# A change to a kernel

A Trainium2 kernel in raw Bass. Each change is traced through the code before it is run; then its result is given, and at the end why.

## The inputs

From the reference program:

~~~python
kernel_name = 'mk_audio_tower_d2_tok_audfeat1024_r4_3ebbc2'
~~~

The reference program's inputs, by name, type and shape:

~~~text
x: float32 [64, 375, 256]
L0_tok_conv_w: float32 [256, 256, 2]
L0_tok_conv_b: float32 [256]
L0_tok_ln_gamma: float32 [256]
L0_tok_ln_beta: float32 [256]
L0_attn_qkv_proj: float32 [768, 256]
L0_attn_qkv_bias: float32 [768]
L0_attn_out_proj: float32 [256, 256]
L0_attn_out_bias: float32 [256]
L0_ffn_w_gate: float32 [704, 256]
L0_ffn_w_up: float32 [704, 256]
L0_ffn_w_down: float32 [256, 704]
L1_attn_omega: float32 [64, 64]
L1_attn_wq: float32 [1024, 256]
L1_attn_wk: float32 [1024, 256]
L1_attn_wv: float32 [1024, 256]
L1_attn_wo: float32 [256, 1024]
L1_attn_bo: float32 [256]
L1_ffn_ln_gamma: float32 [256]
L1_ffn_ln_beta: float32 [256]
L1_ffn_fc1_q: int32 [256, 1024]
L1_ffn_fc1_scales: float32 [2, 1024]
L1_ffn_fc1_bias: float32 [1024]
L1_ffn_fc2_q: int32 [1024, 256]
L1_ffn_fc2_scales: float32 [8, 256]
L1_ffn_fc2_bias: float32 [256]
~~~

## The kernel

This version passes the check below. Parts that the changes do not touch are left out, as marked.

~~~python
import numpy as np
from contextlib import ExitStack
import concourse.bass as bass
from concourse import mybir
fp32 = mybir.dt.float32
fp32r = mybir.dt.float32r
int32 = mybir.dt.int32
ALU = mybir.AluOpType
ACT = mybir.ActivationFunctionType
AX = mybir.AxisListType
BATCH, SEQ, DM = 64, 375, 256
TOK = (SEQ + 1) // 2
EPS = 1e-5
KC = DM // 128
# ... lines 15 to 47 left out
def wait_for(eng, sem, count, last, per=1):
# ... lines 49 to 59 left out
    def wait(self):
        self.eng.wait_ge(self.sem, self.base + self.n)
# ... lines 62 to 104 left out
def layer0(nc, x, conv_w, conv_b, tok_g, tok_b, qkv_w, q_b, k_b, v_b, out_w, out_b, gate_w, up_w, down_w,
           h2_dram, ident, eps, exponent, w1, w1_loaded, wq, wk, wv, wo):
    with ExitStack() as ctx:
        def sb(name, shape, dt=fp32):
            return ctx.enter_context(nc.sbuf_tensor(name, shape, dt))
        def sem(name):
            return ctx.enter_context(nc.semaphore(name))
        conv_sb = sb("conv_sb", [128, 2 * KC, DM])
        q_sb, k_sb, v_sb = (sb(n, [128, KC, DM]) for n in ("q_sb", "k_sb", "v_sb"))
# ... lines 114 to 128 left out
        kT = sb("kT", [128, KC, 128])
# ... lines 130 to 156 left out
        gu = ctx.enter_context(nc.psum_tensor("gu", [128, 2, 512], fp32))
# ... lines 158 to 169 left out
        S = {n: sem(n) for n in (
            "stats_seen", "scores_seen", "rs0", "rs1", "rs2", "x_loaded0", "x_loaded1", "x_high", "x_low", "conv_done", "y_step", "ln0", "gb_step", "st1",
            "ln1_ready", "ln1_transposed", "ln1T_copied", "qk_done", "v_done", "qk_copied", "kblk_ready", "vblk_ready",
            "scores_done", "shift_step", "probs_ready", "p_transposed", "PT_copied", "pv_done", "att_step",
            "att_transposed", "attT_copied", "outproj_done", "h1_step", "h1b_ready", "ln2_ready", "xq_step", "xabs_ready", "xq_ready",
            "xq_transposed", "xqT_copied", "xqT_split", "gate_done", "up_done", "tanh_done", "hh_step", "hqa_step", "hv_ready", "habs_ready", "hqb_step",
            "hq_ready", "hq_transposed", "hqT_copied", "hqT_split", "down_done", "h2_ready", "h2_stored0", "h2_stored1")}
        QK, YS, H1S, ST1, HH, SHIFT, ATT = 2 * KC, 3, 3, 2, 4, 2, 2
# ... lines 178 to 180 left out
        def exists(t, lag):
            return not isinstance(t, int) or 0 <= t - lag < TILES
        def wait(eng, name, count, per=1):
            wait_for(eng, S[name], count, TILES, per)
        def wait_step(eng, name, tile, per, k):
            if isinstance(tile, int) and not 0 <= tile < TILES:
                wait(eng, name, tile + 1, per)
            else:
                eng.wait_ge(S[name], tile * per + k)
        def bank_free(eng, t, prior, others):
            for name, tile, per, k in prior + (others if isinstance(t, int) else []):
                wait_step(eng, name, tile, per, k)
        def wait_stored(eng, name, t, par):
            if not isinstance(t, int) or t >= 0:
                eng.wait_ge(S[f"{name}{par}"], t * 16 + (32 - 16 * par))
        def slots(eng, slot, weights):
            first = 6
            last = first + (TILES - first) // 2 * 2 - 4
            for t in range(first):
                weights(t)
                slot(t, t % 2)
            with nc.Fori(first, last, 2, engines=(eng.engine,), hint_back_edge=True) as t:
                slot(t, 0)
                slot(t + 1, 1)
            for t in range(last, TILES + 4):
                slot(t, t % 2)
        with nc.Block() as block:
            @block.sync
            def _(sp):
                def load(t, par):
                    wait(sp, "x_low", t - 1)
                    sp.dma_start(xT[par][:].rearrange("p c t -> p (c t)"), x[bass.ds(t * 128, 128), :])\
                        .then_inc(S[f"x_loaded{par}"], 16)
                def store(w, par):
                    wait(sp, "h2_ready", w + 1)
                    for j in range(2):
                        dst = h2_dram[:, bass.ds(2 * w + j, 1), :].rearrange("b a d -> b (a d)")
                        sp.dma_start(dst, h2[par][64 * j:64 * j + 64, :]).then_inc(S[f"h2_stored{par}"], 16)
                def k_blocks(t):
                    wait_step(sp, "qk_copied", t, QK, KC)
                    for j in range(4):
                        for r in range(2):
                            p = slice(64 * r + D0 * j, 64 * r + D0 * (j + 1))
                            sp.dma_start(kblk[p, :, j, :], kT[p, :, :]).then_inc(S["kblk_ready"], 16)
                def slot(t, par):
                    if exists(t, -1):
                        load(t + 1, 1 - par)
                    if exists(t, 4):
                        store(t - 4, par)
                    if exists(t, 0):
                        k_blocks(t)
                def weights(t):
                    if t == 0:
                        sp.dma_start(conv_sb[:], conv_w.rearrange("(c p) n -> p c n", p=128)).then_inc(wconv, 16)
                        load(0, 0)
                        for n, src in (("gate", gate_w), ("up", up_w)):
                            rows = 128 * (GROUPS - 1)
                            sp.dma_start(wraw[n][:, 0:GROUPS - 1, :], src[0:rows, :].rearrange("(j p) k -> p j k", p=128))\
                                .then_inc(W[n]["loaded"], 16)
                            sp.dma_start(wraw[n][0:LAST, GROUPS - 1, :], src[rows:F0, :]).then_inc(W[n]["loaded"], 16)
                            if n == "gate":
                                for dst, v in ((convb_bc, conv_b), (tokg_bc, tok_g), (tokb_bc, tok_b)):
                                    sp.dma_start(dst[:], row_bc(v, 128)).then_inc(wsmall, 16)
                                for dst, v in ((qb_col, q_b), (kb_col, k_b), (vb_col, v_b)):
                                    sp.dma_start(dst[:], v).then_inc(wsmall, 16)
                                for dst, v in ((q_sb, qkv_w[0]), (k_sb, qkv_w[1]), (v_sb, qkv_w[2])):
                                    sp.dma_start(dst[:], v.rearrange("(c p) n -> p c n", p=128)).then_inc(wqkv, 16)
                                sp.dma_start(outw_sb[:], out_w.rearrange("(c p) n -> p c n", p=128)).then_inc(wout, 16)
                                sp.dma_start(outb_bc[:], row_bc(out_b, 128)).then_inc(wout, 16)
                        sp.dma_start(wraw["down"][:], down_w.rearrange("(c p) k -> p c k", p=128)).then_inc(W["down"]["loaded"], 16)
                        sp.wait_ge(vones, 9)
                    if t == 5:
                        for dst, v in (("wq_sb", wq), ("wk_sb", wk), ("wv_sb", wv), ("wo_sb", wo)):
                            sp.dma_start(w1[dst][:], v.rearrange("(c p) n -> p c n", p=128)).then_inc(w1_loaded, 16)
                slots(sp, slot, weights)
                for par in range(2):
                    wait_stored(sp, "h2_stored", TILES - 2 + (TILES + par) % 2, par)
            @block.tensor
            def _(pe):
                def transposes(dst, srcs, done):
                    for o, s in srcs:
                        w = s.shape[1]
# ... lines 263 to 269 stand in the diff
                            for c in range(KC):
                                last = pe.matmul(gu[64 * e:64 * e + 64, 1, 128 * n:128 * (n + 1)],
                                                 ln1T[:, c, 64 * n:64 * n + 64], v_sb[:, c, 128 * e:128 * (e + 1)],
                                                 start=c == 0, stop=c == KC - 1)
                    last.then_inc(S["v_done"], 1)
                def conv(t, par):
                    bank_free(pe, t, [("h2_ready", t - 5, 1, 1)], [("h1_step", t - 3, H1S, 1), ("y_step", t - 1, YS, 1)])
                    wait(pe, "x_low", t + 1)
                    for c in range(2 * KC):
                        last = product3(pe, cv[:, 0:DM], [x[:, c, :] for x in xTs], [w[:, c, :] for w in conv_w0],
                                        c == 0, c == 2 * KC - 1)
                    last.then_inc(S["conv_done"], 1)
                def xq_transpose(t):
                    bank_free(pe, t, [("ln1T_copied", t - 1, 1, 1)],
                              [("attT_copied", t - 3, 1, 1), ("xqT_split", t - 4, 1, 1)])
                    wait(pe, "xq_ready", t - 2)
                    transposes(tp, [(128 * c, xq[:, 128 * c:128 * (c + 1)]) for c in range(KC)], "xq_transposed")
                def scores(t):
                    if isinstance(t, int) and t == 1:
                        pe.wait_ge(wfold, 5 + KC)
                    if isinstance(t, int) and t == 2:
                        pe.wait_ge(wlow, 4)
                    wait(pe, "qk_copied", t, QK)
                    wait(pe, "kblk_ready", t, 16 * KB)
                    wait(pe, "att_step", t - 1, ATT)
                    pe.sem_inc(S["scores_seen"], 1)
                    for c in range(KC):
                        for r in range(2):
                            for n in range(2):
                                p = slice(64 * r, 64 * r + 64)
                                last = pe.matmul(sc[64 * n:64 * n + 64, r, 256 * c:256 * (c + 1)],
                                                 qT[p, c, 64 * n:64 * n + 64], kblk[p, c, :, 64 * n:64 * n + 64], start=True, stop=True)
                    last.then_inc(S["scores_done"], 1)
                def half_product(b, w, r, done):
                    for c in range(KC):
                        last = product3(pe, gu[:, b, 0:GW], [x[:, c, :] for x in xqT],
                                        [x[:, c, r * GW:(r + 1) * GW] for x in w], c == 0, c == KC - 1)
                    last.then_inc(S[done], 1)
                def gate(t, r):
                    if r == 0:
                        bank_free(pe, t, [("qk_copied", t - 1, QK, QK)], [("hh_step", t - 4, HH, 3)])
                        wait(pe, "xqT_split", t - 2)
                    else:
                        wait_step(pe, "hh_step", t - 3, HH, 1)
                    half_product(0, gate_w0, r, "gate_done")
                def up(t, r):
                    if r == 0:
                        bank_free(pe, t, [("vblk_ready", t - 1, 4, 4)], [("hh_step", t - 4, HH, HH)])
                    else:
                        wait_step(pe, "hh_step", t - 3, HH, 2)
                    half_product(1, up_w0, r, "up_done")
                def att_transpose(t):
                    bank_free(pe, t, [("xqT_split", t - 3, 1, 1)],
                              [("ln1T_copied", t - 1, 1, 1), ("attT_copied", t - 3, 1, 1)])
                    wait(pe, "att_step", t - 1, ATT)
                    av = att[:].rearrange("p h d -> p (h d)")
                    transposes(tp, [(128 * c, av[:, 128 * c:128 * (c + 1)]) for c in range(KC)], "att_transposed")
                def hq_transpose(t):
                    if isinstance(t, int) and t == 4:
                        pe.wait_ge(wlow, 4 + 4)
                    bank_free(pe, t, [("PT_copied", t - 2, 1, 1)], [("hqT_split", t - 5, 2, 2)])
                    wait(pe, "hq_ready", t - 3)
                    for f, (o, w) in enumerate(F0C):
                        last = pe.transpose(pt[0:w, f // 4, 128 * (f % 4):128 * (f % 4 + 1)], hq[:, o:o + w], ident[:])
                    last.then_inc(S["hq_transposed"], 1)
                def outproj(t):
                    bank_free(pe, t, [("y_step", t, YS, 1)], [("h2_ready", t - 5, 1, 1), ("h1_step", t - 3, H1S, 1)])
                    wait(pe, "attT_copied", t - 1)
                    for c in range(KC):
                        last = pe.matmul(cv[:, 0:DM], attT[:, c, :], outw_sb[:, c, :], start=c == 0, stop=c == KC - 1)
                    last.then_inc(S["outproj_done"], 1)
                def down(t):
                    bank_free(pe, t, [("h1_step", t - 2, H1S, 1)], [("y_step", t, YS, 1), ("h2_ready", t - 5, 1, 1)])
                    wait(pe, "hqT_split", t - 3, 2)
                    for f, (o, w) in enumerate(F0C):
                        last = product3(pe, cv[:, 0:DM], [x[0:w, f, :] for x in hqT], [x[0:w, f, :] for x in down_w0],
                                        f == 0, f == len(F0C) - 1)
                    last.then_inc(S["down_done"], 1)
                def ln1_transpose(t):
                    bank_free(pe, t, [("attT_copied", t - 2, 1, 1)],
                              [("xqT_split", t - 3, 1, 1), ("ln1T_copied", t - 1, 1, 1)])
                    wait(pe, "ln1_ready", t + 1)
                    transposes(tp, [(128 * c, ln1[:, 128 * c:128 * (c + 1)]) for c in range(KC)], "ln1_transposed")
                def p_transpose(t):
                    bank_free(pe, t, [("hqT_split", t - 4, 2, 2)], [("PT_copied", t - 2, 1, 1)])
                    wait(pe, "probs_ready", t)
                    for i in range(PAIRS):
                        last = pe.transpose(pt[:, i // 4, 128 * (i % 4):128 * (i % 4 + 1)],
                                            P[:, 2 * i:2 * i + 2, :], ident[:])
                    last.then_inc(S["p_transposed"], 1)
# ... lines 360 to 373 stand in the diff
                    for r in range(2):
                        for c in range(KC):
                            for m in range(2):
                                i = 4 * c + 2 * r + m
                                for n in range(2):
                                    last = pe.matmul(sc[64 * n:64 * n + 64, 0, VW * i:VW * (i + 1)],
                                                     PT[:, 4 * r + 2 * c + m, 64 * n:64 * n + 64], vblk[par][:, i, n, :],
                                                     start=True, stop=True)
                    last.then_inc(S["pv_done"], 1)
                def slot(t, par):
                    if exists(t, 0):
                        conv(t, par)
                    if exists(t, 1):
                        v_product(t)
                    if exists(t, 3):
                        xq_transpose(t)
                    if exists(t, 1):
                        scores(t)
                    if exists(t, 3):
                        gate(t, 0)
                    if exists(t, 2):
                        att_transpose(t)
                    if exists(t, 4):
                        hq_transpose(t)
                    if exists(t, 3):
                        up(t, 0)
                    if exists(t, 2):
                        outproj(t)
                    if exists(t, 3):
                        gate(t, 1)
                        up(t, 1)
                    if exists(t, 4):
                        down(t)
                    if exists(t, 0):
                        ln1_transpose(t)
                    if exists(t, 1):
                        p_transpose(t)
                    if exists(t, 0):
                        qk_product(t)
                    if exists(t, 1):
                        pv_product(t, 1 - par)
                def weight_rows(n, c, bank):
                    o = bank[:].rearrange("p a b -> p (a b)")
                    for j in range(GROUPS):
                        rows = 128 if j < GROUPS - 1 else LAST
                        last = pe.transpose(o[:, 128 * j:128 * j + rows], wraw[n][0:rows, j, 128 * c:128 * (c + 1)],
                                            ident[0:rows, 0:rows])
                    last.then_inc(wtrans, 1)
                def weights(t):
                    if t == 0:
                        pe.wait_ge(vones, 9)
                        pe.wait_ge(wconv_lo, 1)
                    if t == 1:
                        pe.wait_ge(wfold, 4 + KC)
                        pe.wait_ge(wout, 32)
                        for c in range(KC):
                            last = pe.matmul(sc[:, 0, 0:DM], vb_wide[:, c, :], outw_sb[:, c, :], start=c == 0,
                                             stop=c == KC - 1)
                        last.then_inc(vbias, 1)
                    if t == 2:
                        pe.wait_ge(W["gate"]["ready"], 1)
                        pe.wait_ge(S["PT_copied"], 1)
                        weight_rows("gate", 0, pt)
                        pe.wait_ge(S["att_step"], ATT)
                        weight_rows("gate", 1, sc)
                        pe.wait_ge(W["up"]["ready"], 1)
                        pe.wait_ge(wlow, 1)
                        weight_rows("up", 0, pt)
                        pe.wait_ge(wlow, 2)
                        weight_rows("up", 1, sc)
                    if t == 4:
                        pe.wait_ge(W["down"]["ready"], 1)
                        pe.wait_ge(S["PT_copied"], 3)
                        for c in range(KC):
                            if c == 1:
                                pe.wait_ge(wlow, 4 + 2)
                            o = pt[:].rearrange("p a b -> p (a b)")
                            for f, (b, w) in enumerate(F0C):
                                last = pe.transpose(o[0:w, 128 * f:128 * (f + 1)], wraw["down"][:, c, b:b + w], ident[:])
                            last.then_inc(wtrans, 1)
                slots(pe, slot, weights)
            @block.scalar
            def _(act):
                def copy(dst, src, done):
                    act.activation(dst, src, ACT.Copy).then_inc(S[done], 1)
# ... lines 459 to 472 stand in the diff
                    wait(act, "h2_ready", t - 4)
                    copy(h1b[par][:], h1[par][:], "h1b_ready")
                def v_copy(t, par):
                    wait(act, "v_done", t)
                    wait(act, "pv_done", t - 2)
                    for e in range(2):
                        p = slice(64 * e, 64 * e + 64)
                        for n in range(2):
                            c = e * (D0 + 1)
                            copy(vblk[par][p, :, n, c:c + D0],
                                 gu[p, 1, 128 * n:128 * (n + 1)].rearrange("p (i d) -> p i d", d=D0), "vblk_ready")
                def tanh(z, r):
                    wait_step(act, "gate_done", z, 2, r + 1)
                    if r == 0:
                        wait_step(act, "hh_step", z - 1, HH, 3)
                    else:
                        wait_step(act, "hh_step", z, HH, 1)
                    act.activation(tanh_g[:], gu[:, 0, 0:GW], ACT.Tanh, scale=0.5).then_inc(S["tanh_done"], 1)
                def att_copy(t):
                    wait(act, "att_transposed", t - 1)
                    wait(act, "outproj_done", t - 2)
                    copy(attT[:], tp[:, 0:256], "attT_copied")
                def exponentials(t):
                    wait(act, "shift_step", t, SHIFT)
                    act.activation(P[:], P[:], ACT.Exp, scale=SCALE0).then_inc(S["probs_ready"], 1)
                def hq_copy(t):
                    wait(act, "hq_transposed", t - 3)
                    wait(act, "down_done", t - 4)
                    copy(hqT[0][:, 0:5, :], pt[:].rearrange("p a b -> p (a b)")[:, 0:640].rearrange("p (f t) -> p f t", t=128),
                         "hqT_copied")
                    copy(hqT[0][0:64, 5, :], pt[0:64, 1, 128:256], "hqT_copied")
                def ln1_copy(t):
                    wait(act, "ln1_transposed", t + 1)
                    wait(act, "v_done", t)
                    copy(ln1T[:], tp[:, 0:256], "ln1T_copied")
                    if isinstance(t, int) and t == 0:
                        weight_magnitude("gate")
                def probs_copy(t):
                    wait(act, "p_transposed", t)
                    wait(act, "pv_done", t - 1)
                    copy(PT[:].rearrange("p i t -> p (i t)"), pt[:].rearrange("p a b -> p (a b)"), "PT_copied")
                def xq_magnitude(t):
                    wait_step(act, "xq_step", t - 2, XQ, XM)
                    magnitude(binade_x[:], ln2[:], "xabs_ready")
                def hq_magnitude(t):
                    wait(act, "hv_ready", t - 2)
                    wait(act, "hqb_step", t - 3, ROUND2_OPS)
                    magnitude(binade[:], hh[:], "habs_ready")
                def xq_copy(t):
                    wait(act, "xq_transposed", t - 2)
                    wait(act, "up_done", t - 3, 2)
                    copy(xqT[0][:], tp[:, 0:256].rearrange("p (c t) -> p c t", c=KC), "xqT_copied")
                def normalize(dst, src, k, done):
                    act.activation(dst, src, ACT.Identity, bias=nbias[:, k, :], scale=rstd[:, k, :]).then_inc(S[done], 1)
                def ln0_normalize(t):
                    wait(act, "rs0", t + 1, 4)
                    wait(act, "gb_step", t, 3)
                    wait(act, "ln1_ready", t)
                    normalize(h0[:], y0[:], 0, "ln0")
                def ln1_normalize(t):
                    wait(act, "rs1", t + 1, 4)
                    wait(act, "ln1_transposed", t)
                    normalize(ln1[:], h0[:], 1, "ln1_ready")
                def ln2_normalize(t, par):
                    wait(act, "rs2", t - 1, 4)
                    wait(act, "xq_step", t - 2, XQ)
                    normalize(ln2[:], h1[par][:], 2, "ln2_ready")
                def x_copy(t, par):
                    act.wait_ge(S[f"x_loaded{par}"], t * 8 + (16 - 8 * par))
                    wait(act, "conv_done", t)
                    copy(xTs[0][:], xT[par][:], "x_high")
                def slot(t, par):
                    if exists(t, 3):
                        xq_copy(t)
                    if exists(t, 1):
                        v_copy(t, 1 - par)
                    if exists(t, -1):
                        x_copy(t + 1, 1 - par)
                    if exists(t, 3):
                        tanh(t - 3, 0)
                    if exists(t, 2):
                        att_copy(t)
                    if exists(t, 0):
                        ln0_normalize(t)
                    if exists(t, 4):
                        hq_copy(t)
                    if exists(t, 1):
                        exponentials(t)
                    if exists(t, 3):
                        tanh(t - 3, 1)
                    if exists(t, 0):
                        ln1_normalize(t)
                    if exists(t, 2):
                        ln2_normalize(t, par)
                    if exists(t, 3):
                        h1_copy(t, 1 - par)
                    if exists(t, 0):
# ... lines 570 to 581 stand in the diff
                    act.activation(wmag[n][:], wflat[n], ACT.Abs, scale=SLOPE).then_inc(W[n]["abs"], 1)
                def weights(t):
                    if t == 0:
                        x_copy(0, 0)
                        act.wait_ge(wfold, 4)
                        act.activation(conv_w0[0][:], conv_sb[:], ACT.Copy).then_inc(wconv_hi, 1)
                        act.wait_ge(wsmall, 16 * 6)
                    if t == 1:
                        weight_magnitude("up")
                    if t == 2:
                        for n in range(2 * KC):
                            act.wait_ge(wtrans, n + 1)
                            bank = (pt, sc)[n % 2][:].rearrange("p a b -> p (a b)")
                            copy_weight((gate_w0, up_w0)[n // KC][0][:, n % KC, :], bank[:, 0:F0])
                    if t == 3:
                        weight_magnitude("down")
                    if t == 4:
                        for c in range(KC):
                            act.wait_ge(wtrans, 2 * KC + c + 1)
                            o = pt[:].rearrange("p a (f k) -> p (a f) k", k=128)
                            copy_weight(down_w0[0][:, 0:GROUPS - 1, 128 * c:128 * (c + 1)], o[:, 0:GROUPS - 1, :])
                            copy_weight(down_w0[0][0:LAST, GROUPS - 1, 128 * c:128 * (c + 1)], o[0:LAST, GROUPS - 1, :])
                def copy_weight(dst, src):
                    act.activation(dst, src, ACT.Copy).then_inc(whigh, 1)
                slots(act, slot, weights)
            @block.vector
            def _(dve):
                def row_statistics(st, k, src):
                    st.wait()
                    st.add(dve.bn_stats(stats[:, k, :], src))
                def row_moments(st, k):
                    st.wait_alone(S["stats_seen"])
                    st.add(dve.bn_aggr(moments[:, k, :], stats[:, k, :]))
                    st.end()
                def hq_round(z):
                    wait(dve, "habs_ready", z + 1)
                    wait(dve, "hq_transposed", z)
                    st = Steps(dve, S["hqb_step"], z, ROUND2_OPS)
                    fp4_round2(dve, st, hh[:], binade[:], hq[:])
                    st.end()
                def conv_read(t):
                    wait(dve, "conv_done", t + 1)
                    wait(dve, "ln0", t)
                    st = Steps(dve, S["y_step"], t, YS)
                    st.add(dve.tensor_tensor(y0[:], cv[:, 0:DM], convb_bc[:], ALU.add))
                    return st
                def score_blocks():
                    return sc[:].rearrange("p c (h k) -> p (c h) k", k=64)
                def score_max(y):
                    wait(dve, "scores_done", y + 1)
                    st = Steps(dve, S["shift_step"], y, SHIFT)
                    st.add(dve.tensor_reduce(rowmax[:], score_blocks(), AX.X, ALU.max))
                    return st
                def score_shift(y, st):
                    wait(dve, "p_transposed", y)
                    st.wait()
                    st.add(dve.tensor_tensor(P[:], score_blocks(), rowmax[:].unsqueeze(2).broadcast_to([128, H0, 64]),
                                             ALU.subtract))
                    st.end()
                def glu_gate(z, r):
                    wait_step(dve, "tanh_done", z, 2, r + 1)
                    if r == 0:
                        wait(dve, "hqb_step", z, ROUND2_OPS)
                    dve.scalar_tensor_tensor(hh[:, r * GW:(r + 1) * GW], tanh_g[:], 1.0, gu[:, 0, 0:GW], ALU.add, ALU.mult)\
                        .then_inc(S["hh_step"], 1)
                def glu_up(z, r):
                    g = hh[:, r * GW:(r + 1) * GW]
                    wait_step(dve, "up_done", z, 2, r + 1)
                    dve.wait_ge(S["hh_step"], z * HH + (2 * r + 1))
                    dve.tensor_tensor(g, g, gu[:, 1, 0:GW], ALU.mult).then_inc(S["hh_step"], 1)
                def hq_scales(z):
                    wait(dve, "hq_ready", z)
                    wait(dve, "hh_step", z + 1, HH)
                    st = Steps(dve, S["hqa_step"], z, SCALE_OPS)
                    fp4_scales(dve, st, hh[:], small, 128, F0, gain=2.0)
                    st.end()
                def h1_add(y, par):
                    wait(dve, "outproj_done", y + 1)
                    wait(dve, "gb_step", y + 1, 3)
                    wait(dve, "h1b_ready", y - 1)
# ... lines 662 to 885 left out
def layer1(nc, omega, bo, ln_g, ln_b, fc1_q, fc1_s, fc1_b, fc2_q, fc2_s, fc2_b, h2_dram, out, ident, eps, exponent,
           w1, w1_memory, w1_loaded):
    GCH = SLOTS * CH
    with ExitStack() as ctx:
        def sb(name, shape, dt=fp32):
            return ctx.enter_context(nc.sbuf_tensor(name, shape, dt))
        def split(name, shape):
            return sb(name + "_hi", shape, fp32r), sb(name + "_lo", shape, fp32r)
        def sem(name):
            return ctx.enter_context(nc.semaphore(name))
# ... lines 896 to 1012 left out
        S = {n: sem(n) for n in (
            "stats_seen", "scores_seen", "h2_loaded", "stat3", "rs3", "xn_ready", "h3_start", "xn_transposed", "xT_hi", "xT_lo",
            "v_done", "v_copied_dve", "v_copied_act", "qk_done", "qk_hi", "qk_lo", "sq_hi", "sq_lo", "proj_done",
# ... lines 1016 to 1023 left out
        def wait(eng, name, slot_count, per=1):
            wait_for(eng, S[name], slot_count, SLOTS, per)
# ... lines 1026 to 1059 left out
        with nc.Block() as block:
# ... lines 1061 to 1084 left out
            def _(pe):
                read = [[], []]
                def bank_free(i):
                    for name, count in read[i]:
                        pe.wait_ge(S[name], count)
                    read[i].clear()
                def c1_qk(s, c, g):
                    if c == 0:
                        wait(pe, "xT_lo", s + 1, KC)
                    for i, w in enumerate((wq, wk)):
                        bank_free(i)
# ... lines 1096 to 1098 left out
                        last.then_inc(S["qk_done"], 1)
# ... lines 1100 to 1156 left out
                def v_pair(s, j):
                    for q in range(QT):
                        if q % 2 == 0:
                            bank_free(q // 2)
# ... lines 1161 to 1167 left out
                def transpose_rows(src, done):
                    for k in range(KC):
                        bank_free(k)
# ... lines 1171 to 1173 left out
                def xn_transpose(s):
                    wait(pe, "xn_ready", s + 1, QT)
                    for k in range(KC):
                        bank_free(k)
# ... lines 1178 to 1187 left out
                def fc1(s, f):
                    if f == 0:
                        wait(pe, "hT_lo", s + 1, KC)
                    for k in range(KC):
                        bank_free(k)
# ... lines 1193 to 1196 left out
                def rows_product(s, lhs, w, j, done, added):
                    for q in range(QT):
                        if q % 2 == 0:
                            bank_free(q // 2)
# ... lines 1201 to 1234 left out
            def _(act):
                def copy(dst, src, done):
                    act.activation(dst, src, ACT.Copy).then_inc(S[done], 1)
                def ec1(g):
                    for i in range(2):
                        act.wait_ge(S["qk_done"], 2 * g + (i + 1))
# ... lines 1241 to 1270 left out
                def fc1(s, f):
# ... lines 1272 to 1275 left out
                    act.activation(pre[f % 2][:], A[:, 0, 0:NT], ACT.Identity, bias=fc1b[:, f:f + 1],
# ... lines 1277 to 1516 left out
~~~

## The check

Each version is built for the chip and then run in the instruction-level simulator with its race detector on. The run must end, and the outputs must be finite and agree with the reference within bounds. A version can fail by a data race, a semaphore race, a deadlock, NaN or inf, wrong values, a read of memory that it has not written, or a refusal by the build. The simulator fills memory that was never written with NaN and refuses most reads of bytes that still belong to an earlier tile.

## Change 1, to the kernel above

~~~diff
--- before.py
+++ after.py
@@ -263,7 +263,7 @@
                         last = pe.transpose(dst[0:w, o:o + 128], s, ident[:])
                     last.then_inc(S[done], 1)
                 def v_product(t):
-                    bank_free(pe, t, [("hh_step", t - 4, HH, HH)], [("vblk_ready", t - 2, 4, 4)])
+                    bank_free(pe, t, [("qk_copied", t - 1, QK, KC)], [("hh_step", t - 4, HH, HH), ("vblk_ready", t - 2, 4, 4)])
                     wait(pe, "ln1T_copied", t)
                     for n in range(2):
                         for e in range(2):
@@ -360,14 +360,14 @@
                 def qk_product(t):
                     if isinstance(t, int) and t == 0:
                         pe.wait_ge(wqkv, 16 * 3)
-                    bank_free(pe, t, [("hh_step", t - 3, HH, 3)], [("qk_copied", t - 1, QK, QK)])
+                    bank_free(pe, t, [("hh_step", t - 3, HH, HH)], [("qk_copied", t - 1, QK, QK), ("vblk_ready", t - 1, 4, 4)])
                     wait(pe, "ln1T_copied", t + 1)
-                    for w, o in ((q_sb, 0), (k_sb, 256)):
+                    for b, w in ((1, k_sb), (0, q_sb)):
                         for m in range(KC):
                             for c in range(KC):
-                                last = pe.matmul(gu[:, 0, o + 128 * m:o + 128 * (m + 1)], w[:, c, 128 * m:128 * (m + 1)],
+                                last = pe.matmul(gu[:, b, 128 * m:128 * (m + 1)], w[:, c, 128 * m:128 * (m + 1)],
                                                  ln1T[:, c, :], start=c == 0, stop=c == KC - 1)
-                    last.then_inc(S["qk_done"], 1)
+                        last.then_inc(S["qk_done"], 1)
                 def pv_product(t, par):
                     wait(pe, "PT_copied", t)
                     wait(pe, "vblk_ready", t, 4)
@@ -459,14 +459,15 @@
                 def magnitude(dst, src, done):
                     act.activation(dst, src, ACT.Abs, scale=SLOPE).then_inc(S[done], 1)
                 def q_copy(t):
+                    wait(act, "qk_done", t + 1, 2)
                     for m in range(KC):
                         act.activation(qT[:, m, :], gu[:, 0, 128 * m:128 * (m + 1)], ACT.Identity,
                                        bias=qb_col[:, m:m + 1]).then_inc(S["qk_copied"], 1)
                 def k_copy(t):
-                    wait(act, "qk_done", t + 1)
+                    wait_step(act, "qk_done", t, 2, 1)
                     wait(act, "scores_done", t)
                     for c in range(KC):
-                        act.activation(kT[:, c, :], gu[:, 0, 256 + 128 * c:256 + 128 * (c + 1)], ACT.Identity,
+                        act.activation(kT[:, c, :], gu[:, 1, 128 * c:128 * (c + 1)], ACT.Identity,
                                        bias=kb_col[:, c:c + 1]).then_inc(S["qk_copied"], 1)
                 def h1_copy(t, par):
                     wait_step(act, "h1_step", t - 3, H1S, 1)
@@ -570,12 +571,13 @@
                         ln1_copy(t)
                     if exists(t, 1):
                         probs_copy(t)
+                    if exists(t, 0):
+                        k_copy(t)
                     if exists(t, 2):
                         xq_magnitude(t)
                     if exists(t, 3):
                         hq_magnitude(t)
                     if exists(t, 0):
-                        k_copy(t)
                         q_copy(t)
                 def weight_magnitude(n):
                     act.wait_ge(W[n]["scaled"], 1)
~~~

### Trace

1. The diff, hunk by hunk.
- `v_product`: the loop-time wait becomes `qk_copied` (t-1, QK, KC). The `hh_step` wait on t-4 moves to the integer-only list. It touches PSUM `gu` bank 1.
- `qk_product`: `hh_step` (t-3) rises from 3 to HH=4, and an integer-only `vblk_ready` (t-1,4,4) is added. K is now computed first into `gu[:, 1, 0:256]`, and Q second into `gu[:, 0, 0:256]`. `qk_done` gets 2 increments per tile.
- `q_copy` waits for `qk_done` at 2(t+1). `k_copy` waits for 2t+1 and reads bank 1.
- ACT slot: `k_copy` moves ahead of `xq_magnitude` and `hq_magnitude`, while `q_copy` stays last.

2. Shapes. `gu` is [128, 2, 512] fp32, so index 1 of the middle dimension selects one 2 KiB bank. K with m=0,1 takes columns 0:128 and 128:256 of bank 1, and Q the same columns of bank 0. `k_copy` reads `gu[:, 1, 128*c:128*(c+1)]` with `kb_col`, and `q_copy` reads `gu[:, 0, 128*m:...]` with `qb_col`. The tuples `(1, k_sb)` and `(0, q_sb)` pair bank and weight to match. No operand changes engine or memory kind, and each matmul still fills 128 columns of one bank.

3. Accumulation bits. Could `start=True` of m=1 clear an open group in the same bank? For each (b, m) the c loop runs start at c=0 to stop at c=1 before the next m begins, so no group is open. The Trainium skill's PSUM page says the clear touches bits and not data, so the finished m=0 block survives. The first accumulating write of `v_product` and of `up` in bank 1 uses start as well.

4. Count of `qk_done`. `last.then_inc` now sits inside the b loop, after the m and c loops. Tile 0 leaves 1 after K and 2 after Q; tile 40 leaves 81 and 82. `k_copy(0)` waits for 0*2+1=1, and `k_copy(40)` for 81. `q_copy(0)` waits for (0+1)*2=2, `q_copy(40)` for 82. The skill's TensorE page says matmuls complete in program order, so value 81 covers all four K matmuls of tile 40. All increments come from one queue. The only printed layer-0 waiters are these two; the DVE remainder is left out.

5. Who frees bank 1 before K of tile t? The PE order in a slot is `v_product(t)`, `gate(t,0)`, `up(t,0)`, `gate(t,1)`, `up(t,1)`, then `qk_product(t)`. For t>=3 the last reader of bank 1 is `glu_up(t-3, 1)`, the fourth `hh_step` increment of its tile. At t=3 the wait is 0*4+4=4, and at t=40 it is 37*4+4=152. The old value 3 would have been too small, and the raised count covers it. Bank 0's reader `glu_gate(z,1)` is increment 3, and it waits for `tanh_done`, so both banks are covered.

6. Slots without `up`. At t=0, `vblk_ready` with tile -1 becomes a wait with count 0. At t=1, `v_product(1)` wrote bank 1 and `v_copy(1)` raises `vblk_ready` to 4; the wait is 0*4+4=4. At t=2 it is 8. At t>=3, `up(t,0)` already waits for `vblk_ready` t*4. Inside the loop, which starts at t=6, the integer-only list is absent, but `up` exists there, so V is read out before K overwrites it.

7. Who frees bank 1 before `v_product(t)`? The previous writer is `qk_product(t-1)` and the reader is `k_copy(t-1)`, whose two copies are the first two of the four `qk_copied` increments. The wait is (t-1)*4+2: 2 at t=1, 158 at t=40. `k_copy` still precedes `q_copy` on ACT, so 2 means K is read. In the loop the direct wait for `hh_step` t-4 is gone. Does anything replace it? PE itself waited for (t-4)*4+4 in `qk_product(t-1)`, on the same queue, before writing K. That line orders `glu_up(t-4,1)` ahead of `v_product(t)` and `v_copy(t)`.

8. `gate(t,0)` on bank 0 waits for `qk_copied` t-1 with QK, which is t*4, so `q_copy(t-1)` is finished. In the tail, t=TILES+1 and TILES+2, `gate` falls back on `hh_step` (t-4, 3) and `up` on `hh_step` (t-4, 4). `v_product` last runs at t=TILES, where tile TILES-1 is valid for `qk_copied`.

9. Bank collisions. While ACT reads K from bank 1, PE writes Q to bank 0: separate banks. Then `pv_product` writes `sc`, and the next slot's `conv` writes `cv`. The first return to bank 1 is `v_product(t+1)`, closed in step 7. DVE's reads of bank 1 in `glu_up` wait for `up_done`, behind `vblk_ready`, and for bank 0 `glu_gate` waits for `tanh_done`, behind `gate_done` and `qk_copied`.

10. SBUF reuse. `kT` is overwritten in `k_copy(t)` after `scores_done` t, which follows `kblk_ready` for tile t-1, so the DMAs from `kT` have landed. `qT` is overwritten in `q_copy(t)`, after the same ACT queue passed that `scores_done` wait. `k_blocks` waits for 4t+2, still K first. `ln1T` is overwritten by `ln1_copy(t)` after `v_done` t, and `v_product(t)` sits behind `qk_product(t-1)` on PE.

11. Could the new order block? `k_copy(t)` now holds back both magnitudes until K is computed. K needs `ln1T_copied` t+1 (ACT, earlier in the slot), the `p_transpose` before it on PE, and `hh_step` (t-3) at 4. A cycle needs DVE to wait for `xabs_ready` or `habs_ready` of slot t before `glu_up(t-3,1)`. For `habs_ready` that cannot be sensible: `hq_magnitude` waits for `hv_ready`, and it reads the full `hh` of tile t-3, with `hq_scales` waiting for all four `hh_step`.

12. For `xabs_ready`, `xq_magnitude(t)` needs the XM step on `ln2` of tile t-2, and ACT issues `ln2_normalize(t)` after `tanh(t-3, 1)`. The magnitude also sits after `probs_copy(t)`, which needs PE past `up(t,1)`. Thus the inputs of `glu_up(t-3,1)` are available before this magnitude. DVE's actual slot order is left out, so this is the part the printed lines leave open; no printed line places the rounding first.

13. `pv_product(t)` follows `qk_product(t)` and needs `PT_copied` t and `vblk_ready` t, both issued before `k_copy` on ACT. The next slot's `xq_transpose(t+1)` waits for `xq_ready`, reached after the magnitude, with no demand back on `k_copy` that PE has not already met. In slot 0, `k_copy(0)` waits for 1 and `scores_done` 0, and `wqkv` is waited by PE first. The drain is free of new waits beyond t=TILES.

14. Weighing. Bank ownership, counts and accumulation all close. The riskiest new access is K written into `gu` bank 1, after `up` and V; it is closed by `("hh_step", t - 3, HH, HH)`, with `vblk_ready` (t-1,4,4) for the first slots. The remaining doubt is the hidden DVE order for a deadlock, judged small. The forecast is a pass.

Verdict before the run: it passes the check (chance of passing: 88 in 100).

### Result

The version passed the check. It also gave the right result on a Trainium2 chip.

## Why change 1 passed

A near version failed with a data race:

~~~text
PsumBankConflict: PSUM bank conflict (core 0): Activation READ(gu) and the earlier PE WRITE(gu) both use PSUM bank 6, partitions 0-31, and nothing orders them: the earlier instruction is PE instruction #22 and engine Activation is only synchronized with PE instructions through #18.
Prior Instruction I-333 :  PE Matmult out=[dt.float32@gu_set+128:[[1024, 128], [1, 128]]] in=[dt.float32@ln1T_set+128:[[256, 128], [1, 128]], dt.float32@q_sb_set+384:[[512, 128], [1, 128]]] start_tensor_calc=False stop_tensor_calc=True tile_size=(128, 128) tile_position=(0, 0)  update:S[qk_done]++1
[cut]
~~~

From that version to this one:

~~~diff
--- before.py
+++ after.py
@@ -264,5 +264,5 @@
                     last.then_inc(S[done], 1)
                 def v_product(t):
-                    bank_free(pe, t, [("hh_step", t - 4, HH, HH)], [("vblk_ready", t - 2, 4, 4)])
+                    bank_free(pe, t, [("qk_copied", t - 1, QK, KC)], [("hh_step", t - 4, HH, HH), ("vblk_ready", t - 2, 4, 4)])
                     wait(pe, "ln1T_copied", t)
                     for n in range(2):
@@ -361,10 +361,10 @@
                     if isinstance(t, int) and t == 0:
                         pe.wait_ge(wqkv, 16 * 3)
-                    bank_free(pe, t, [("hh_step", t - 3, HH, 3)], [("qk_copied", t - 1, QK, QK)])
+                    bank_free(pe, t, [("hh_step", t - 3, HH, HH)], [("qk_copied", t - 1, QK, QK), ("vblk_ready", t - 1, 4, 4)])
                     wait(pe, "ln1T_copied", t + 1)
-                    for w, o in ((k_sb, 256), (q_sb, 0)):
+                    for b, w in ((1, k_sb), (0, q_sb)):
                         for m in range(KC):
                             for c in range(KC):
-                                last = pe.matmul(gu[:, 0, o + 128 * m:o + 128 * (m + 1)], w[:, c, 128 * m:128 * (m + 1)],
+                                last = pe.matmul(gu[:, b, 128 * m:128 * (m + 1)], w[:, c, 128 * m:128 * (m + 1)],
                                                  ln1T[:, c, :], start=c == 0, stop=c == KC - 1)
                         last.then_inc(S["qk_done"], 1)
@@ -468,5 +468,5 @@
                     wait(act, "scores_done", t)
                     for c in range(KC):
-                        act.activation(kT[:, c, :], gu[:, 0, 256 + 128 * c:256 + 128 * (c + 1)], ACT.Identity,
+                        act.activation(kT[:, c, :], gu[:, 1, 128 * c:128 * (c + 1)], ACT.Identity,
                                        bias=kb_col[:, c:c + 1]).then_inc(S["qk_copied"], 1)
                 def h1_copy(t, par):
~~~

The easiest place to break it is ACT reading K while PE is still computing Q. `k_copy` now waits for `qk_done` only up to 2t+1, which marks the end of the four K matmuls and says nothing about Q. That is safe because `for b, w in ((1, k_sb), (0, q_sb))` puts K in bank 1 of `gu` and Q in bank 0.

In the near version both products were in `gu[:, 0, ...]`, at columns 256 and 0. Its message names PE #22, a matmul with `q_sb_set+384` into `gu_set+128`, which is the last Q matmul. ACT was synchronized through #18, four matmuls earlier, at the end of K. The message does not name the read, but it is likely `k_copy`. The columns are disjoint, but the deciding rule, from the message and the Trainium skill's PSUM page alike, goes by bank and 32-partition quadrant.

Moving K creates new duties in bank 1. `("hh_step", t - 3, HH, HH)` covers the `glu_up` reads, and `("vblk_ready", t - 1, 4, 4)` covers V in the slots before `up` exists. `("qk_copied", t - 1, QK, KC)` holds `v_product` until both K copies are done. The old `hh_step` wait is inherited from the preceding `qk_product` on the PE queue.

The trace in hindsight. The forecast was right. Step 9 decided it: K is read from bank 1 while Q is written to bank 0. Steps 5 to 7 close the other claims on bank 1. The recounted values hold: 81 and 82 for `qk_done` at tile 40, 152 for `hh_step`, 158 for `qk_copied`. Steps 11 and 12 rested partly on DVE's slot order, which is left out; the finished runs in the simulator and on the chip settle that deadlock doubt.

To carry over. When a completion signal is split so that a reader can start on the first half of a product, check that the second half is written to another PSUM bank or 32-partition quadrant, or waits for that reader, then recheck every earlier reader and later writer of the bank that the moved half now uses.
